# A change to a kernel

A Trainium2 kernel in raw Bass. Each change is traced through the code before it is run; then its result is given, and at the end why.

## The inputs

From the reference program:

~~~python
kernel_name = 'mk_adj_preln_d1_adj_256_b18c82'
_drawn_inputs = setup_inputs
def setup_inputs(seed: int = 0):
    np.random.seed(seed)
    _w = jnp.asarray
    def _rec_inputs():
        import jax
        import jax.numpy as jnp
        _gk = jax.random.key(seed)
        x = -0.000929 + 1 * jax.random.normal(jax.random.fold_in(_gk, 1), (8192, 256), jnp.float32)
        _w = (1.0 + jnp.arange(8192, dtype=jnp.float32)) ** -0.5
        _w = _w / _w.mean()
        _pij = jnp.clip(0.00195312 * _w[:, None] * _w[None, :], 0.0, 1.0)
        _a = jax.random.uniform(jax.random.fold_in(_gk, 2), (8192, 8192)) < _pij
        _a = jnp.logical_or(_a, jnp.eye(8192, dtype=bool))
        _af = _a.astype(jnp.float32)
        _af = _af * jax.random.uniform(jax.random.fold_in(_gk, 3), (8192, 8192), jnp.float32, 0.05, 1)
        adj = _af
        return x, adj
    x, adj = _rec_inputs()
    def _L0_gnn_setup():
        import jax, jax.numpy as jnp
        import numpy as np
        N = 4096
        IN = 256
        H = 8
        D = 32
        ALPHA = 0.2
        key = jax.random.key(seed)
        ks = jax.random.split(key, 9)
        xav = lambda k, sh: jax.random.normal(k, sh, jnp.float32) * np.float32(np.sqrt(2.0 / (sh[0] + sh[-1])))
        return {'x': jax.random.normal(ks[0], (N, IN), jnp.float32), 'adj_matrix': jax.random.uniform(ks[1], (N, N), jnp.float32), 'W': xav(ks[2], (H * D, IN)), 'We': xav(ks[3], (H, 1)), 'be': jnp.zeros((H,), jnp.float32), 'a_src': xav(ks[4], (H, D)), 'a_dst': xav(ks[5], (H, D)), 'Wr': xav(ks[6], (H * D, IN)), 'br': jnp.zeros((H * D,), jnp.float32)}
    _L0_gnn_all = _L0_gnn_setup()
    _L0_gnn_in = {k: v for k, v in _L0_gnn_all.items() if k in ('W', 'We', 'be', 'a_src', 'a_dst', 'Wr', 'br', )}
    del _L0_gnn_all
    return {
        "x": x,
        "adj": adj,
        "L0_gnn_W": _L0_gnn_in["W"],
        "L0_gnn_We": _L0_gnn_in["We"],
        "L0_gnn_be": _L0_gnn_in["be"],
        "L0_gnn_a_src": _L0_gnn_in["a_src"],
        "L0_gnn_a_dst": _L0_gnn_in["a_dst"],
        "L0_gnn_Wr": _L0_gnn_in["Wr"],
        "L0_gnn_br": _L0_gnn_in["br"],
    }
def setup_inputs(seed=0):
    import zlib
    import numpy as np
    out = dict(_drawn_inputs(seed))
    spreads = {'L0_gnn_be': (0.0, 2.0), 'L0_gnn_br': (0.0, 0.1)}
    factors = {'L0_gnn_We': 2.95, 'L0_gnn_a_src': 2.996}
    for name, (base, spread) in spreads.items():
        noise = np.random.default_rng([zlib.crc32(name.encode()), seed]).standard_normal(out[name].shape)
        drawn = base * np.exp(spread * noise) if base else spread * noise
        out[name] = jnp.asarray(drawn.astype(out[name].dtype))
    for name, factor in factors.items():
        out[name] = (out[name] * factor).astype(out[name].dtype)
    return out
~~~

## The kernel

This version passes the check below. Parts that the changes do not touch are left out, as marked.

~~~python
from contextlib import ExitStack
import numpy as np
import concourse.bass as bass
from concourse import mybir
ALU = mybir.AluOpType
ACT = mybir.ActivationFunctionType
F32 = mybir.dt.float32
U32 = mybir.dt.uint32
I32 = mybir.dt.int32
AX_X = mybir.AxisListType.X
P = 128
N = 8192
IN = 256
H = 8
D = 32
HD = H * D
TILES = N // P
UNITS = TILES // 2
ROW = HD + H
ALPHA = 0.2
EPS = 1e-5
NEG = -1e30
# ... lines 23 to 33 stand in the diff
        bounds.append(max(bounds[-1] + 8, int(round(N * (s / n) ** 2))))
    return bounds
def gat_kernel(nc, x, adj, W, We, be, a_src, a_dst, Wr, br, out):
    table = nc.dram_tensor("table", (N + PAD, ROW), F32, kind="Internal").ap()
# ... lines 38 to 43 stand in the diff
            return ctx.enter_context(nc.semaphore(name))
        banks = ctx.enter_context(nc.psum_tensor("banks", [P, 8, 512], F32))
        ps_hnT = banks[:, 0:2, :].rearrange("p u (b n) -> p u b n", b=2)
        ps_hd = banks[:, 2:6, 0:ROW + H].rearrange("p (u b) n -> p u b n", u=2)
        ps_dst = banks[:, 2:6, 384:512].rearrange("p (u b) n -> p u b n", u=2)
        ps_res = banks[:, 6:8, :].rearrange("p u (b n) -> p u b n", b=2)
# ... lines 50 to 56 stand in the diff
        w_all = sb("w_all", [P, 2, 528])
        eps = sb("eps", [P, 1])
# ... lines 59 to 86 stand in the diff
        rsum = sb("rsum", [P, H])
        rinv = sb("rinv", [P, H])
        res_sb = sb("res_sb", [P, 2, HD])
        out_sb = sb("out_sb", [P, 2, HD])
        gflat = gath[:, :, :].rearrange("p k r -> p (k r)")
        at = [0]
# ... lines 93 to 108 left out
        assert at[0] <= GSLOTS * ROW
        bias_m = gflat[:, 0:N]
        dst_bc = gflat[:, N:2 * N]
# ... lines 112 to 141 stand in the diff
        @block.sync
        def _(sp):
            sp.dma_start(w_sb, W.rearrange("(q p) n -> p q n", p=P)).then_inc(S["w_in"], 16)
            sp.dma_start(wr_sb, Wr.rearrange("(q p) n -> p q n", p=P)).then_inc(S["w_in"], 16)
            sp.dma_start(brow[:, :], br.rearrange("(a n) -> a n", a=1)).then_inc(S["small_in"], 16)
            sp.dma_start(be_all[:, :], be.partition_broadcast(P)).then_inc(S["small_in"], 16)
            sp.dma_start(we_all[:, :], We.rearrange("h a -> (h a)").partition_broadcast(P)).then_inc(S["small_in"], 16)
            sp.wait_ge(S["blk_zero"], 1)
            for q in range(2):
                for r in range(4):
                    h = 4 * q + r
                    for o, a in ((0, a_dst), (H, a_src)):
                        sp.dma_start(a_blk[D * r:D * r + D, q, o + h:o + h + 1],
                                     a[h, :].rearrange("(d a) -> d a", a=1)).then_inc(S["blk_in"], 16)
            with sp.Fori(0, UNITS // 4) as i:
                for q in range(4):
# ... lines 158 to 187 stand in the diff
                    sp.dma_start(dres[:, :], resid[bass.ts(t, P), :]).then_inc(S["d_res"], 16)
                    with sp.Fori(0, H // 2) as hp:
                        for b in range(2):
                            g = n * H + hp * 2 + b
# ... lines 192 to 202 stand in the diff
            pool.memset(eps[:, :], EPS).then_inc(S["eps_set"], 1)
            pool.memset(a_blk, 0.0).then_inc(S["blk_zero"], 1)
            pool.memset(flags[:, :], 1.0).then_inc(S["flag_init"], 1)
            for n, base in seg_base.items():
                bounds = segments(n)
                for s in range(n):
                    last = pool.memset(base[:, 8 * s:8 * s + 8], float(bounds[s] + PAD))
            last.then_inc(S["base_set"], 1)
            pool.wait_ge(S["ones_set"], 1)
            pool.affine_select(out=ident[:, :], in_=ones[:, :], compare_op=ALU.is_equal, fill=0.0,
                               base=0, pattern=[[-1, P]], channel_multiplier=1).then_inc(S["ident_set"], 1)
            with pool.Fori(0, UNITS // 2) as i:
                for q in range(2):
                    u = 2 * i + q
                    pool.wait_ge(S["hd_copied"], u + 1)
                    pool.dma_start(by_unit(table[PAD:, :], u), hd_sb[:, q, :, 0:ROW]).then_inc(S[f"hd_out{q}"], 16)
# ... lines 219 to 225 left out
                    pool.wait_ge(S[f"{q}{b}"], 16 * (UNITS // 2))
            pool.memset(gflat, 0.0).then_inc(S["gath_zero"], 1)
# ... lines 228 to 262 stand in the diff
            for c in range(2):
                dve.wait_ge(S["wt_done"], c + 1)
                v.tensor_copy(w_all[:, c, 0:HD], ps_w[:, 0:HD])
                v.tensor_copy(w_all[:, c, 272:528], ps_w[:, HD:2 * HD])
                v.tensor_copy(w_all[:, c, HD:HD + 16], ps_w2[:, 0:16]).then_inc(S["wt_copied"], 1)
            dve.sem_inc(S["x_free"], 4)
            dve.wait_ge(S["small_in"], 48)
            def normalize(u, q):
                i = u // 4 if isinstance(u, int) else u >> 2
                dve.wait_ge(S[f"x_in{q}"], 16 * i + 16)
                for b in range(2):
                    last = v.bn_stats(stat[:, q, b, :], x_sb[:, q, b, :])
                last.then_inc(S["bn_done"], 1)
                hold(dve, S["bn_done"], u + 1)
                for b in range(2):
                    last = v.bn_aggr(mv[:, q, b, :], stat[:, q, b, :])
# ... lines 279 to 284 left out
                for b in range(2):
                    last = v.tensor_scalar(hn[:, q % 2, b, :], x_sb[:, q, b, :], mv[:, q, b, 0:1],
                                           rstd[:, q, b:b + 1], ALU.subtract, ALU.mult)
                last.then_inc(S["hn_done"], 1)
            def add_biases(u, q):
# ... lines 290 to 299 left out
                dve.sem_inc(S["x_free"], 1)
# ... lines 301 to 308 left out
            for u in range(UNITS - 2, UNITS):
                add_biases(u, u % 4)
# ... lines 311 to 342 stand in the diff
                vb = val8[:, 0:VN].bitcast(U32)
                v.scalar_tensor_tensor(out=key_lo[:, 0:VN], in0=vb, scalar=LOW, in1=idx8[:, 0:VN],
# ... lines 345 to 410 stand in the diff
                                ).then_inc(S["z_ready"], 1)
                dve.wait_ge(S["exped"], c + 1)
                v.tensor_reduce(rsum[:, :], prob[:, 0:K * H].rearrange("p (k h) -> p h k", h=H), AX_X, ALU.add
                                ).then_inc(S["summed_p"], 1)
                dve.wait_ge(S["summed_p"], c + 1)
                v.reciprocal(rinv[:, :], rsum[:, :]).then_inc(S["recip"], 1)
                dve.wait_ge(S["recip"], c + 1)
                prv = prob[:, 0:K * H].rearrange("p (k h) -> p k h", h=H)
# ... lines 419 to 454 stand in the diff
                    hold(dve, S["d_mask"], n + 1)
                    def finish(g, h, b):
# ... lines 457 to 463 stand in the diff
                    def scores(g, h, b):
                        dve.wait_ge(S["d_dst"], g * 16 + 16)
                        dve.wait_ge(S["d_pv"], g + 1)
                        v.scalar_tensor_tensor(out=u_sb[b], in0=a_t, scalar=we_all[:, bass.ds(h, 1)], in1=dst_bc,
                                               op0=ALU.mult, op1=ALU.add).then_inc(S["d_u1"], 1)
                        hold(dve, S["d_u1"], g + 2)
                        v.tensor_tensor_reduce(u_sb[b], u_sb[b], bias_m, 1.0, -3e38, ALU.add, ALU.max,
                                               umax[:, b:b + 1]).then_inc(S["d_u2"], 1)
                        dve.wait_ge(S["d_u2"], g + 1)
                        v.tensor_tensor(ushift[:, b:b + 1], umax[:, b:b + 1],
                                        s_all[:, bass.ds(t, 1), bass.ds(h, 1)].rearrange("p a h -> p (a h)"),
                                        ALU.add).then_inc(S["d_m1"], 1)
                        dve.wait_ge(S["d_m1"], g + 1)
# ... lines 477 to 499 left out
                    leak(G + 7, 7, 1)
# ... lines 501 to 506 stand in the diff
            act.wait_ge(S["eps_set"], 1)
# ... lines 508 to 513 left out
            def copies(u, q):
                act.wait_ge(S["proj_done"], u + 1)
                if not isinstance(u, int) or u >= 2:
                    half = u // 2 if isinstance(u, int) else u >> 1
                    act.wait_ge(S[f"hd_out{q % 2}"], half * 16)
# ... lines 519 to 539 left out
            for b in range(2):
# ... lines 541 to 583 stand in the diff
                        s.activation(u_sb[b], u_sb[b], ACT.Identity,
                                     bias=s_all[:, bass.ds(t, 1), bass.ds(h, 1)].rearrange("p a h -> p (a h)")
                                     ).then_inc(S["d_src"], 1)
                    def head(g, h, b, last):
                        act.wait_ge(S["d_leak"], g + 1)
                        s.activation(u_sb[b], u_sb[b], ACT.Exp, bias=nmax[:, b:b + 1],
                                     accum_out=uden[:, b:b + 1]).then_inc(S["d_exp"], 1)
                        for q in range(16):
                            if q == 10 and not last:
                                add_source(g + 1, h + 1, 1 - b)
# ... lines 594 to 599 stand in the diff
                        for b in range(2):
                            head(G + hp * 2 + b, hp * 2 + b, b, False)
# ... lines 602 to 604 left out
                    act.dma_start(out[bass.ts(t, P), :], dout[:, :]).then_inc(S["d_out"], 16)
# ... lines 606 to 611 stand in the diff
            pe.wait_ge(S["ident_set"], 1)
            pe.wait_ge(S["w_in"], 32)
            pe.wait_ge(S["blk_in"], 16 * 16)
            for c in range(2):
# ... lines 616 to 620 left out
                for q in range(2):
                    last = m.matmul(ps_w2[:, 0:16], w_sb[:, q, c * P:(c + 1) * P], a_blk[:, q, :],
# ... lines 623 to 626 left out
            def turn(u, q):
                pe.wait_ge(S["hn_done"], u + 1)
                for b in range(2):
                    for c in range(2):
                        last = m.transpose(ps_hnT[:, q % 2, b, c * P:(c + 1) * P],
                                           hn[:, q % 2, b, c * P:(c + 1) * P], ident[:, :])
                last.then_inc(S["hnT_ps"], 1)
            def maps(u, q):
# ... lines 635 to 639 left out
                for b in range(2):
# ... lines 641 to 649 left out
                    last = m.matmul(ps_res[:, q, b, :], ones[0:1, :], brow[:, :], start=False, stop=True)
                last.then_inc(S["proj_done"], 1)
# ... lines 652 to 655 left out
            with pe.Fori(1, UNITS // 4) as i:
                for q in range(4):
# ... lines 658 to 676 stand in the diff
            m.matmul(ps_flag_row[0:1, 0:TILES], flagT[:, :], ident[0:TILES, 0:TILES], start=True, stop=True
                     ).then_inc(S["fl_row"], 1)
            pe.sem_inc(S["d_pv"], 2)
# ... lines 680 to 701 stand in the diff
                                for r in range(4):
                                    last = m.transpose(ps_pt[:, q % 2, r * P:(r + 1) * P],
                                                       u_sb[b][:, (4 * q + r) * P:(4 * q + r + 1) * P], ident[:, :])
                                last.then_inc(S["d_tr"], 1)
                                if q:
                                    weighted(q - 1)
# ... lines 708 to 714 stand in the diff
    import numpy as _np
# ... lines 716 to 720 left out
    for name in _INS:
        a = _np.ascontiguousarray(inputs[name])
        arrays[f"in_{name}_dram"] = a
        args.append(nc.dram_tensor(f"in_{name}_dram", a.shape, _mybir.dt.from_np(a.dtype), kind="ExternalInput").ap())
    for i, (shape, dtype) in enumerate(_OUTS):
        dt = _mybir.dt.from_np(_np.dtype(dtype))
        args.append(nc.dram_tensor(f"out_{i}_dram", shape, dt, kind="ExternalOutput").ap())
# ... lines 728 to 731 left out
~~~

## The check

Each version is built for the chip and then run in the instruction-level simulator with its race detector on. The run must end, and the outputs must be finite and agree with the reference within bounds. A version can fail by a data race, a semaphore race, a deadlock, NaN or inf, wrong values, a read of memory that it has not written, or a refusal by the build. The simulator fills memory that was never written with NaN and refuses most reads of bytes that still belong to an earlier tile.

## Change 1, to the kernel above

~~~diff
--- before.py
+++ after.py
@@ -23,11 +23,34 @@
 PAD = 64
 JBITS = 17
 LOW = (1 << JBITS) - 1
-GSLOTS = 96
-FIRST = 2
-PHASES = [(2, 4, 64, 48), (4, 8, 56, 48), (8, 16, 40, 24), (16, 32, 32, 16), (32, 64, 24, 16)]
-KMAX = max(p[2] for p in PHASES)
+GSLOTS = 94
+FIRST = 1
+PHASES = [(1, 2, 75, 96), (2, 3, 63, 48), (3, 4, 60, 48), (4, 5, 52, 48), (5, 6, 46, 48), (6, 7, 44, 48),
+          (7, 8, 42, 48), (8, 16, 38, 24), (16, 24, 31, 16), (24, 32, 28, 16), (32, 56, 23, 16), (56, 64, 21, 16)]
+KMAX = 8 * (max(p[2] for p in PHASES) // 8 + 1)
 VMAX = 8 * max(p[3] for p in PHASES)
+ACT_SLOTS = 8
+GROUP = 8
+class Phase:
+    def __init__(self, spec, landed):
+        self.t0, self.t1, self.K, self.segs = spec
+        self.n = self.t1 - self.t0
+        self.c0 = self.t0 - FIRST
+        self.rounds = self.K // 8 + 1
+        self.single = self.K > GSLOTS // 2
+        self.landed = landed
+        self.loop = self.n > 1
+    def slot0(self, b):
+        return 0 if self.single else b * (GSLOTS // 2)
+def plan():
+    landed, phases = [0, 0], []
+    for spec in PHASES:
+        ph = Phase(spec, list(landed))
+        assert ph.n == 1 or ph.n % 2 == 0
+        for c in range(ph.c0, ph.c0 + ph.n):
+            landed[c % 2] += 16 * ph.K
+        phases.append(ph)
+    return phases
 def segments(n):
     bounds = [0]
     for s in range(1, n + 1):
@@ -38,6 +61,7 @@
     resid = nc.dram_tensor("resid", (N, HD), F32, kind="Internal").ap()
     dst_rows = nc.dram_tensor("dst_rows", (H, N), F32, kind="Internal").ap()
     with ExitStack() as ctx:
+        phases = plan()
         def sb(name, shape, dt=F32):
             return ctx.enter_context(nc.sbuf_tensor(name, shape, dt))
         def sem(name):
@@ -50,7 +74,8 @@
         ps_w, ps_w2 = banks[:, 6, :], banks[:, 7, :]
         ps_sum = banks[:, 0:2, 0:HD]
         ps_pt = banks[:, 2:4, :]
-        ps_out = banks[:, 4:6, 0:D]
+        ps_acc = banks[0:D, 4:6, 0:P]
+        ps_out = banks[:, 4:6, 256:256 + D]
         ps_flag, ps_flag_row = banks[:, 6, :], banks[:, 7, :]
         ident = sb("ident", [P, P])
         ones = sb("ones", [P, P])
@@ -59,28 +84,24 @@
         brow = sb("brow", [1, HD])
         be_all = sb("be_all", [P, H])
         we_all = sb("we_all", [P, H])
-        seg_base = {n: sb(f"seg_base{n}", [P, n * 8]) for n in sorted({p[3] for p in PHASES})}
+        seg_base = {n: sb(f"seg_base{n}", [P, n * 8]) for n in sorted({ph.segs for ph in phases})}
         s_all = sb("s_all", [P, TILES, H])
         flags = sb("flags", [P, TILES])
         flagT = sb("flagT", [TILES, 1])
         flag_row = sb("flag_row", [1, TILES], I32)
+        group_row = sb("group_row", [1, TILES // GROUP], I32)
         adj_sb = sb("adj_sb", [P, 2, N])
         gath = sb("gath", [P, GSLOTS, ROW])
-        val8 = sb("val8", [P, VMAX])
-        idx8 = sb("idx8", [P, VMAX], U32)
-        jpad = sb("jpad", [P, VMAX], U32)
-        key_lo = sb("key_lo", [P, VMAX], U32)
-        key_hi = sb("key_hi", [P, VMAX], U32)
-        slot_lo = sb("slot_lo", [P, KMAX], U32)
-        slot_hi = sb("slot_hi", [P, KMAX], U32)
-        jcol = sb("jcol", [P, KMAX], U32)
-        far = sb("far", [P, KMAX])
+        work = sb("work", [P, 5 * VMAX + 4 * KMAX])
+        val8, idx8, jpad, key_lo, key_hi = (work[:, i * VMAX:(i + 1) * VMAX] for i in range(5))
+        idx8, jpad, key_lo, key_hi = (w.bitcast(U32) for w in (idx8, jpad, key_lo, key_hi))
+        slot_lo, slot_hi, jcol, far = (work[:, 5 * VMAX + i * KMAX:5 * VMAX + (i + 1) * KMAX] for i in range(4))
+        slot_lo, slot_hi, jcol = (w.bitcast(U32) for w in (slot_lo, slot_hi, jcol))
         offs = sb("offs", [P, 2, KMAX], U32)
-        aval = sb("aval", [P, KMAX], U32)
+        aval = sb("aval", [P, 2, KMAX], U32)
         ahi = sb("ahi", [P, KMAX], U32)
-        off_mask = sb("off_mask", [P, KMAX])
+        off_mask = sb("off_mask", [P, 2, KMAX])
         pre = sb("pre", [P, 2, KMAX * H])
-        z = sb("z", [P, KMAX * H])
         prob = sb("prob", [P, KMAX * H])
         flag8 = sb("flag8", [P, 1])
         rmax = sb("rmax", [P, H])
@@ -112,30 +133,43 @@
         u_sb = [adj_sb[:, 1, :], gflat[:, 2 * N:3 * N]]
         a_t = adj_sb[:, 0, :]
         pt_sb = pre[:, :, 0:512]
-        h_sb = sb("h_sb", [P, TILES * D])
+        ot_sb = sb("ot_sb", [D, 2, P])
+        h_sb = [work[:, 0:TILES * D], work[:, TILES * D:2 * TILES * D]]
         umax = sb("umax", [P, 2])
         ushift = sb("ushift", [P, 2])
         uleak = sb("uleak", [P, 2])
         nmax = sb("nmax", [P, 2])
         uden = sb("uden", [P, 2])
         urec = sb("urec", [P, 2])
-        dres = sb("dres", [P, HD])
-        dout = sb("dout", [P, HD])
+        dres = prob[:, 0:HD]
+        dout = prob[:, HD:2 * HD]
         S = {n: sem(n) for n in (
             "ones_set", "held", "ident_set", "blk_zero", "blk_in", "w_in", "small_in", "wt_done", "wt_copied",
             "x_in0", "x_in1", "x_in2", "x_in3", "x_free", "bn_done", "mv_done", "sd_done", "eps_set", "rstd_done", "hn_done", "hnT_ps", "hnT_done",
             "proj_done", "hd_copied", "dst_copied", "s_done", "res_done",
             "hd_out0", "hd_out1", "res_out0", "res_out1", "dst_out0", "dst_out1", "gath_zero", "pad_out", "base_set",
             "adj_in0", "adj_in1", "maxed", "scanned", "jadd", "jshift", "keyed", "masked_keys", "sorted_",
-            "dec1", "dec2", "dec3", "decoded", "az1", "az2", "pre_done", "offs_ready", "flag_a", "flag_b",
+            "dec1", "dec2", "decoded", "az1", "az2", "pre_done", "flag_a", "flag_b",
             "gath_in0", "gath_in1", "z1", "z2", "z3", "z_ready", "exped", "summed_p", "recip", "normed",
             "weighted", "tile_sum", "out_copied", "out_st0", "out_st1", "res_in0", "res_in1",
-            "fl_t", "fl_max", "fl_row", "fl_ready", "flag_init",
-            "d_adj", "d_free", "d_mask", "d_dst", "d_h", "d_u1", "d_u2", "d_m1", "d_m2", "d_m", "d_leak", "d_src", "d_exp",
+            "fl_t", "fl_max", "fl_row", "fl_ready", "gr_ready", "act_weighted", "flag_init",
+            "d_adj", "d_free", "d_mask", "d_dst", "d_h0", "d_h1", "d_acc", "d_ot", "d_oT", "d_u1", "d_u2", "d_m1", "d_m2", "d_m", "d_leak", "d_src", "d_exp",
             "d_tr", "d_ev", "d_used", "d_pv", "d_rec", "d_fin", "d_res", "d_out")}
         def hold(eng, semaphore, value):
             eng.wait_ge(semaphore, value)
             eng.sem_inc(S["held"], 1)
+        def flagged_tiles(eng, body):
+            with eng.Fori(0, TILES // GROUP) as gr:
+                some = eng.value_load(group_row[0:1, bass.ds(gr, 1)], min_val=0, max_val=1)
+                with eng.If(some > 0):
+                    with eng.Fori(0, GROUP) as r:
+                        t = gr * GROUP + r
+                        flag = eng.value_load(flag_row[0:1, bass.ds(t, 1)], min_val=0, max_val=1)
+                        with eng.If(flag > 0):
+                            body(eng, t)
+        def dve_parts(K):
+            n = K - ACT_SLOTS
+            return [(0, (n + 1) // 2), ((n + 1) // 2, n)]
         load_adj = lambda t: adj[bass.ts(t, P), :]
         by_unit = lambda a, u: a[bass.ts(u, 2 * P), :].rearrange("(b p) n -> p b n", p=P)
         block = ctx.enter_context(nc.Block())
@@ -158,30 +192,25 @@
                     u = 4 * i + q
                     sp.wait_ge(S["x_free"], u + 1)
                     sp.dma_start(x_sb[:, q, :, :], by_unit(x, u)).then_inc(S[f"x_in{q}"], 16)
-            c = 0
-            for t0, t1, K, NS in PHASES:
-                def load(t, c, b):
+            for ph in phases:
+                def load(j):
+                    t, c = j + ph.t0, j + ph.c0
+                    b = (ph.c0 + (j if isinstance(j, int) else parity)) % 2
+                    if not isinstance(c, int) or c >= 2:
+                        sp.wait_ge(S["scanned"], c - 1)
                     sp.dma_start(adj_sb[:, b, :], load_adj(t)).then_inc(S[f"adj_in{b}"], 16)
-                if t0 == FIRST:
-                    for t in range(t0, t1):
-                        if c >= 2:
-                            sp.wait_ge(S["scanned"], c - 1)
-                        load(t, c, t % 2)
-                        c += 1
+                if not ph.loop:
+                    load(0)
                 else:
-                    with sp.Fori(0, (t1 - t0) // 2) as i:
-                        for b in range(2):
-                            sp.wait_ge(S["scanned"], 2 * i + (c + b - 1))
-                            load(2 * i + (t0 + b), c, b)
-                    c += t1 - t0
+                    with sp.Fori(0, ph.n // 2) as i:
+                        for parity in range(2):
+                            load(2 * i + parity)
             sp.sem_inc(S["d_free"], 1)
             sp.sem_inc(S["d_u1"], 1)
             done = sp.alloc_register("dense_sp")
             sp.reg_mov(done, 0)
-            sp.wait_ge(S["fl_ready"], 1)
-            with sp.Fori(0, TILES) as t:
-                flag = sp.value_load(flag_row[0:1, bass.ds(t, 1)], min_val=0, max_val=1)
-                with sp.If(flag > 0):
+            sp.wait_ge(S["gr_ready"], 1)
+            def dense_tile(sp, t):
                     n = sp.snap(done)
                     sp.wait_ge(S["d_free"], n + 1)
                     sp.dma_start(a_t, load_adj(t)).then_inc(S["d_adj"], 16)
@@ -192,11 +221,12 @@
                             h = hp * 2 + b
                             sp.wait_ge(S["d_u1"], g + 1)
                             sp.dma_start(dst_bc, dst_rows[bass.ds(h, 1), :].partition_broadcast(P)[:, 0, :]).then_inc(S["d_dst"], 16)
-                            sp.wait_ge(S["d_pv"], g + 2)
-                            sp.dma_start(h_sb[:, :].rearrange("p (c d) -> p c d", d=D),
+                            sp.wait_ge(S["d_pv"], g + 1)
+                            sp.dma_start(h_sb[b][:, :].rearrange("p (c d) -> p c d", d=D),
                                          table[PAD:, :].rearrange("(c p) r -> p c r", p=P)[:, :, bass.ts(h, D)]
-                                         ).then_inc(S["d_h"], 16)
+                                         ).then_inc(S[f"d_h{b}"], 16)
                     sp.reg_add(done, done, 1)
+            flagged_tiles(sp, dense_tile)
         @block.gpsimd
         def _(pool):
             pool.memset(ones[:, :], 1.0).then_inc(S["ones_set"], 1)
@@ -228,35 +258,37 @@
             pool.wait_ge(S["gath_zero"], 1)
             pool.dma_start(table[0:PAD, :], gath[0:PAD, 0, :]).then_inc(S["pad_out"], 16)
             pool.wait_ge(S["pad_out"], 16)
-            c = 0
-            single = False
-            for t0, t1, K, NS in PHASES:
-                if single and K <= GSLOTS // 2:
-                    pool.wait_ge(S["tile_sum"], c)
-                single = K > GSLOTS // 2
-                def gather(i):
-                    for b in range(2):
-                        if not isinstance(i, int) or c + b:
-                            pool.wait_ge(S["tile_sum"], 2 * i + (c + b - (0 if single else 1)))
-                        hold(pool, S["offs_ready"], 2 * i + (c + b + 1))
-                        g0 = 0 if single else b * (GSLOTS // 2)
-                        for k in range(K):
-                            pool.indirect_dma_start(
-                                gath[:, g0 + k, :], None, table[:, :],
-                                bass.IndirectOffsetOnAxis(ap=offs[:, b, k:k + 1], axis=0),
-                                bounds_check=N + PAD - 1, oob_is_err=False).then_inc(S[f"gath_in{b}"], 16)
-                if t1 - t0 == 2:
-                    gather(0)
+            def gather(ph, j, b, after_single):
+                c, t, K = j + ph.c0, j + ph.t0, ph.K
+                pool.wait_ge(S["decoded"], c + 1)
+                pv = pre[:, b, 0:K * H].rearrange("p (k h) -> p k h", h=H)
+                g = nc.gpsimd
+                g.tensor_tensor(pv, aval[:, b, 0:K].bitcast(F32).unsqueeze(2).to_broadcast([P, K, H]),
+                                we_all[:, :].unsqueeze(1).to_broadcast([P, K, H]), ALU.mult).then_inc(S["az1"], 1)
+                pool.wait_ge(S["az1"], c + 1)
+                g.tensor_tensor(pv, pv, s_all[:, bass.ds(t, 1), :].to_broadcast([P, K, H]), ALU.add
+                                ).then_inc(S["az2"], 1)
+                pool.wait_ge(S["az2"], c + 1)
+                g.tensor_tensor(pv, pv, off_mask[:, b, 0:K].unsqueeze(2).to_broadcast([P, K, H]), ALU.add
+                                ).then_inc(S["pre_done"], 1)
+                behind = 0 if ph.single or after_single else 1
+                if not isinstance(c, int) or c - behind > 0:
+                    hold(pool, S["tile_sum"], c - behind)
+                for k in range(K):
+                    pool.indirect_dma_start(
+                        gath[:, ph.slot0(b) + k, :], None, table[:, :],
+                        bass.IndirectOffsetOnAxis(ap=offs[:, b, k:k + 1], axis=0),
+                        bounds_check=N + PAD - 1, oob_is_err=False).then_inc(S[f"gath_in{b}"], 16)
+            was_single = [False, False]
+            for ph in phases:
+                if not ph.loop:
+                    gather(ph, 0, ph.c0 % 2, was_single[1])
                 else:
-                    with pool.Fori(0, (t1 - t0) // 2) as i:
-                        gather(i)
-                c += t1 - t0
-        def gather_counts():
-            base, at = [], 0
-            for t0, t1, K, NS in PHASES:
-                base.append(at)
-                at += (t1 - t0) // 2 * 16 * K
-            return base
+                    assert not any(was_single) and not ph.single
+                    with pool.Fori(0, ph.n // 2) as i:
+                        for q in range(2):
+                            gather(ph, 2 * i + q, (ph.c0 + q) % 2, False)
+                was_single = [was_single[1], ph.single]
         @block.vector
         def _(dve):
             v = nc.vector
@@ -311,32 +343,35 @@
             dve.wait_ge(S["base_set"], 1)
             dve.wait_ge(S["flag_init"], 1)
             dve.wait_ge(S["s_done"], UNITS)
-            bases = gather_counts()
-            rounds_before = []
-            r = 0
-            for t0, t1, K, NS in PHASES:
-                rounds_before.append(r)
-                r += (t1 - t0) * (2 * (K // 8))
-            def scan(ph, j, b):
-                t0, t1, K, NS = PHASES[ph]
-                c = j + (t0 - FIRST)
-                VN = 8 * NS
-                bounds = segments(NS)
-                hold(dve, S[f"adj_in{b}"], (c // 2 if isinstance(c, int) else c >> 1) * 16 + 16)
+            sorted_before, r = [], 0
+            for ph in phases:
+                sorted_before.append(r)
+                r += ph.n * 2 * ph.rounds
+            def halved(c):
+                return c // 2 if isinstance(c, int) else c >> 1
+            def scan(p, j, b):
+                ph = phases[p]
+                c, t, K, R = j + ph.c0, j + ph.t0, ph.K, ph.rounds
+                VN = 8 * ph.segs
+                bounds = segments(ph.segs)
+                hold(dve, S[f"adj_in{b}"], halved(c) * 16 + 16)
                 a = adj_sb[:, b, :]
-                for s in range(NS):
+                for s in range(ph.segs):
                     last = v.max(val8[:, 8 * s:8 * s + 8], a[:, bounds[s]:bounds[s + 1]])
                 last.then_inc(S["maxed"], 1)
                 hold(dve, S["maxed"], c + 1)
-                for s in range(NS):
+                for s in range(ph.segs):
                     last = v.max_index(idx8[:, 8 * s:8 * s + 8], val8[:, 8 * s:8 * s + 8],
                                        a[:, bounds[s]:bounds[s + 1]])
                 last.then_inc(S["scanned"], 1)
                 v.tensor_reduce(flag8[:, :], val8[:, 0:VN].rearrange("p (s e) -> p s e", e=8)[:, :, 7],
                                 AX_X, ALU.max).then_inc(S["flag_a"], 1)
                 dve.wait_ge(S["scanned"], c + 1)
-                v.tensor_tensor(jpad[:, 0:VN], idx8[:, 0:VN], seg_base[NS][:, :], ALU.add).then_inc(S["jadd"], 1)
+                v.tensor_tensor(jpad[:, 0:VN], idx8[:, 0:VN], seg_base[ph.segs][:, :], ALU.add).then_inc(S["jadd"], 1)
                 dve.wait_ge(S["jadd"], c + 1)
+                v.scalar_tensor_tensor(out=jpad[:, 0:VN], in0=val8[:, 0:VN], scalar=0.0, in1=jpad[:, 0:VN],
+                                       op0=ALU.is_gt, op1=ALU.mult).then_inc(S["masked_keys"], 1)
+                dve.wait_ge(S["masked_keys"], c + 1)
                 v.tensor_scalar(idx8[:, 0:VN], jpad[:, 0:VN], JBITS, None, ALU.logical_shift_left
                                 ).then_inc(S["jshift"], 1)
                 dve.wait_ge(S["jshift"], c + 1)
@@ -345,66 +380,51 @@
                                        op0=ALU.bitwise_and, op1=ALU.bitwise_or)
                 v.scalar_tensor_tensor(out=key_hi[:, 0:VN], in0=vb, scalar=JBITS, in1=idx8[:, 0:VN],
                                        op0=ALU.logical_shift_right, op1=ALU.bitwise_or).then_inc(S["keyed"], 1)
-                dve.wait_ge(S["keyed"], c + 1)
+                hold(dve, S["keyed"], c + 1)
                 kl, kh = key_lo[:, 0:VN].bitcast(F32), key_hi[:, 0:VN].bitcast(F32)
-                for k in (kl, kh):
-                    last = v.scalar_tensor_tensor(out=k, in0=val8[:, 0:VN], scalar=0.0, in1=k,
-                                                  op0=ALU.is_gt, op1=ALU.mult)
-                last.then_inc(S["masked_keys"], 1)
-                hold(dve, S["masked_keys"], c + 1)
-                sl, sh = slot_lo[:, 0:K].bitcast(F32), slot_hi[:, 0:K].bitcast(F32)
-                R = K // 8
+                sl, sh = slot_lo[:, 0:8 * R].bitcast(F32), slot_hi[:, 0:8 * R].bitcast(F32)
                 for q in range(R):
                     s8 = slice(8 * q, 8 * q + 8)
                     v.max(sl[:, s8], kl)
                     v.max(sh[:, s8], kh).then_inc(S["sorted_"], 1)
-                    hold(dve, S["sorted_"], j * (2 * R) + (rounds_before[ph] + 2 * q + 1))
+                    hold(dve, S["sorted_"], j * (2 * R) + (sorted_before[p] + 2 * q + 1))
                     if q < R - 1:
                         v.match_replace(kl, sl[:, s8], kl, 0.0)
                         v.match_replace(kh, sh[:, s8], kh, 0.0).then_inc(S["sorted_"], 1)
                     else:
                         v.tensor_scalar(jcol[:, 0:K], slot_lo[:, 0:K], JBITS, None, ALU.logical_shift_right
                                         ).then_inc(S["sorted_"], 1)
-                    hold(dve, S["sorted_"], j * (2 * R) + (rounds_before[ph] + 2 * q + 2))
+                    hold(dve, S["sorted_"], j * (2 * R) + (sorted_before[p] + 2 * q + 2))
                 v.tensor_scalar(far[:, 0:K], jcol[:, 0:K], 1.0, float(2 * N), ALU.is_lt, ALU.mult)
-                v.tensor_scalar(off_mask[:, 0:K], jcol[:, 0:K], 1.0, NEG, ALU.is_lt, ALU.mult).then_inc(S["dec1"], 1)
-                dve.wait_ge(S["dec1"], c + 1)
-                if ph > 0 or not isinstance(j, int) or j >= 2:
-                    pass
-                v.tensor_tensor(offs[:, b, 0:K], jcol[:, 0:K], far[:, 0:K], ALU.add).then_inc(S["offs_ready"], 1)
+                v.tensor_scalar(off_mask[:, b, 0:K], jcol[:, 0:K], 1.0, NEG, ALU.is_lt, ALU.mult
+                                ).then_inc(S["dec1"], 1)
                 v.tensor_scalar(ahi[:, 0:K], slot_hi[:, 0:K], JBITS, 0x7FFFFFFF, ALU.logical_shift_left,
                                 ALU.bitwise_and).then_inc(S["dec2"], 1)
+                dve.wait_ge(S["dec1"], c + 1)
+                v.tensor_tensor(offs[:, b, 0:K], jcol[:, 0:K], far[:, 0:K], ALU.add)
                 dve.wait_ge(S["dec2"], c + 1)
-                v.scalar_tensor_tensor(out=aval[:, 0:K], in0=slot_lo[:, 0:K], scalar=LOW, in1=ahi[:, 0:K],
-                                       op0=ALU.bitwise_and, op1=ALU.bitwise_or).then_inc(S["dec3"], 1)
+                v.scalar_tensor_tensor(out=aval[:, b, 0:K], in0=slot_lo[:, 0:K], scalar=LOW, in1=ahi[:, 0:K],
+                                       op0=ALU.bitwise_and, op1=ALU.bitwise_or).then_inc(S["decoded"], 1)
                 dve.wait_ge(S["flag_a"], c + 1)
-                t = j + t0
-                v.tensor_tensor(flags[:, bass.ds(t, 1)], flag8[:, :], sl[:, K - 1:K], ALU.max
+                v.tensor_tensor(flags[:, bass.ds(t, 1)], flag8[:, :], sl[:, K:K + 1], ALU.max
                                 ).then_inc(S["flag_b"], 1)
-                dve.wait_ge(S["dec3"], c + 1)
-                pv = pre[:, b, 0:K * H].rearrange("p (k h) -> p k h", h=H)
-                v.tensor_tensor(pv, aval[:, 0:K].bitcast(F32).unsqueeze(2).to_broadcast([P, K, H]),
-                                we_all[:, :].unsqueeze(1).to_broadcast([P, K, H]), ALU.mult).then_inc(S["az1"], 1)
-                dve.wait_ge(S["az1"], c + 1)
-                v.tensor_tensor(pv, pv, s_all[:, bass.ds(t, 1), :].to_broadcast([P, K, H]), ALU.add).then_inc(S["az2"], 1)
-                dve.wait_ge(S["az2"], c + 1)
-                v.tensor_tensor(pv, pv, off_mask[:, 0:K].unsqueeze(2).to_broadcast([P, K, H]), ALU.add
-                                ).then_inc(S["pre_done"], 1)
-            def edges(ph, j, b):
-                t0, t1, K, NS = PHASES[ph]
-                c = j + (t0 - FIRST)
-                g0 = 0 if K > GSLOTS // 2 else b * (GSLOTS // 2)
-                half = j // 2 if isinstance(j, int) else j >> 1
-                dve.wait_ge(S[f"gath_in{b}"], half * (16 * K) + (bases[ph] + 16 * K))
+            def edges(p, j, b):
+                ph = phases[p]
+                c, K, g0 = j + ph.c0, ph.K, ph.slot0(b)
+                if isinstance(j, int):
+                    turn = (j - (b - ph.c0) % 2) // 2
+                else:
+                    turn = j >> 1
+                dve.wait_ge(S[f"gath_in{b}"], turn * (16 * K) + (ph.landed[b] + 16 * K))
                 dve.wait_ge(S["pre_done"], c + 1)
-                zv = z[:, 0:K * H].rearrange("p (k h) -> p k h", h=H)
-                v.tensor_tensor(zv, pre[:, b, 0:K * H].rearrange("p (k h) -> p k h", h=H),
-                                gath[:, g0:g0 + K, HD:ROW], ALU.add).then_inc(S["z1"], 1)
+                z = pre[:, b, 0:K * H]
+                zv = z.rearrange("p (k h) -> p k h", h=H)
+                v.tensor_tensor(zv, zv, gath[:, g0:g0 + K, HD:ROW], ALU.add).then_inc(S["z1"], 1)
                 dve.wait_ge(S["z1"], c + 1)
-                v.scalar_tensor_tensor(out=z[:, 0:K * H], in0=z[:, 0:K * H], scalar=ALPHA, in1=z[:, 0:K * H],
+                v.scalar_tensor_tensor(out=z, in0=z, scalar=ALPHA, in1=z,
                                        op0=ALU.mult, op1=ALU.max).then_inc(S["z2"], 1)
                 dve.wait_ge(S["z2"], c + 1)
-                zh = z[:, 0:K * H].rearrange("p (k h) -> p h k", h=H)
+                zh = z.rearrange("p (k h) -> p h k", h=H)
                 v.tensor_reduce(rmax[:, :], zh, AX_X, ALU.max).then_inc(S["z3"], 1)
                 dve.wait_ge(S["z3"], c + 1)
                 v.tensor_tensor(zv, zv, rmax[:, :].unsqueeze(1).to_broadcast([P, K, H]), ALU.subtract
@@ -419,36 +439,35 @@
                 v.tensor_tensor(prv, prv, rinv[:, :].unsqueeze(1).to_broadcast([P, K, H]), ALU.mult
                                 ).then_inc(S["normed"], 1)
                 dve.wait_ge(S["normed"], c + 1)
-                for q in range(2):
-                    ks = K // 2
-                    gv = gath[:, g0 + q * ks:g0 + (q + 1) * ks, 0:HD].rearrange("p k (h d) -> p k h d", d=D)
-                    pb = prob[:, q * ks * H:(q + 1) * ks * H].rearrange("p (k h) -> p k h", h=H)
-                    v.tensor_tensor(gv, gv, pb.unsqueeze(3).to_broadcast([P, ks, H, D]), ALU.mult
+                for lo, hi in dve_parts(K):
+                    gv = gath[:, g0 + lo:g0 + hi, 0:HD].rearrange("p k (h d) -> p k h d", d=D)
+                    pb = prob[:, lo * H:hi * H].rearrange("p (k h) -> p k h", h=H)
+                    v.tensor_tensor(gv, gv, pb.unsqueeze(3).to_broadcast([P, hi - lo, H, D]), ALU.mult
                                     ).then_inc(S["weighted"], 1)
+            par = lambda ph, q: (ph.c0 + q) % 2
             scan(0, 0, 0)
-            for ph, (t0, t1, K, NS) in enumerate(PHASES):
-                n = t1 - t0
-                if n > 2:
-                    with dve.Fori(0, n // 2 - 1) as i:
-                        scan(ph, 2 * i + 1, 1)
-                        edges(ph, 2 * i, 0)
-                        scan(ph, 2 * i + 2, 0)
-                        edges(ph, 2 * i + 1, 1)
-                scan(ph, n - 1, 1)
-                edges(ph, n - 2, 0)
-                if ph + 1 < len(PHASES):
-                    scan(ph + 1, 0, 0)
-                edges(ph, n - 1, 1)
+            for p, ph in enumerate(phases):
+                if ph.loop:
+                    with dve.Fori(0, ph.n // 2 - 1) as i:
+                        for q in range(2):
+                            scan(p, 2 * i + (q + 1), par(ph, q + 1))
+                            edges(p, 2 * i + q, par(ph, q))
+                    scan(p, ph.n - 1, par(ph, 1))
+                    edges(p, ph.n - 2, par(ph, 0))
+                if p + 1 < len(phases):
+                    scan(p + 1, 0, par(phases[p + 1], 0))
+                edges(p, ph.n - 1, par(ph, ph.n - 1))
             dve.wait_ge(S["fl_t"], 1)
             v.tensor_reduce(flagT[:, :], ps_flag[0:TILES, 0:P], AX_X, ALU.max).then_inc(S["fl_max"], 1)
             dve.wait_ge(S["fl_row"], 1)
             v.tensor_scalar(flag_row[:, :], ps_flag_row[0:1, 0:TILES], 0.0, None, ALU.is_gt).then_inc(S["fl_ready"], 1)
+            dve.wait_ge(S["fl_ready"], 1)
+            v.tensor_reduce(group_row[:, :], flag_row[:, :].rearrange("p (g r) -> p g r", r=GROUP), AX_X, ALU.max
+                            ).then_inc(S["gr_ready"], 1)
             done = dve.alloc_register("dense_dve")
             dve.reg_mov(done, 0)
-            dve.wait_ge(S["fl_ready"], 1)
-            with dve.Fori(0, TILES) as t:
-                flag = dve.value_load(flag_row[0:1, bass.ds(t, 1)], min_val=0, max_val=1)
-                with dve.If(flag > 0):
+            dve.wait_ge(S["gr_ready"], 1)
+            def dense_tile(dve, t):
                     n = dve.snap(done)
                     dve.wait_ge(S["d_adj"], n * 16 + 16)
                     v.tensor_scalar(bias_m, a_t, 0.0, NEG, ALU.is_le, ALU.mult).then_inc(S["d_mask"], 1)
@@ -457,7 +476,7 @@
                         dve.wait_ge(S["d_exp"], g + 1)
                         v.reciprocal(urec[:, b:b + 1], uden[:, b:b + 1]).then_inc(S["d_rec"], 1)
                         dve.wait_ge(S["d_rec"], g + 1)
-                        dve.wait_ge(S["d_pv"], g + 3)
+                        dve.wait_ge(S["d_oT"], g + 1)
                         v.scalar_tensor_tensor(out=dout[:, bass.ts(h, D)], in0=ps_out[:, b, :],
                                                scalar=urec[:, b:b + 1], in1=dres[:, bass.ts(h, D)],
                                                op0=ALU.mult, op1=ALU.add).then_inc(S["d_fin"], 1)
@@ -501,6 +520,7 @@
                     finish(G + 6, 6, 0)
                     finish(G + 7, 7, 1)
                     dve.reg_add(done, done, 1)
+            flagged_tiles(dve, dense_tile)
         @block.scalar
         def _(act):
             s = nc.scalar
@@ -541,43 +561,51 @@
                 act.wait_ge(S[f"res_out{b}"], 16 * (UNITS // 2))
             def load_res(t, b):
                 act.dma_start(res_sb[:, b, :], resid[bass.ts(t, P), :]).then_inc(S[f"res_in{b}"], 16)
-            def tile(ph, j, b, i):
-                t0, t1, K, NS = PHASES[ph]
-                c = j + (t0 - FIRST)
-                t = j + t0
-                c2 = i + (t0 - FIRST) // 2
+            def exps(p, j, b):
+                ph = phases[p]
+                c, K = j + ph.c0, ph.K
                 act.wait_ge(S["z_ready"], c + 1)
-                s.activation(prob[:, 0:K * H], z[:, 0:K * H], ACT.Exp).then_inc(S["exped"], 1)
+                s.activation(prob[:, 0:K * H], pre[:, b, 0:K * H], ACT.Exp).then_inc(S["exped"], 1)
+                act.wait_ge(S["normed"], c + 1)
+                for k in range(K - ACT_SLOTS, K):
+                    for h in range(H):
+                        g = gath[:, ph.slot0(b) + k, h * D:(h + 1) * D]
+                        last = s.activation(g, g, ACT.Copy, scale=prob[:, k * H + h:k * H + h + 1])
+                last.then_inc(S["act_weighted"], 1)
+            def store(p, j, b):
+                ph = phases[p]
+                c, t = j + ph.c0, j + ph.t0
                 act.wait_ge(S["tile_sum"], c + 1)
-                if not isinstance(c2, int) or c2:
-                    act.wait_ge(S[f"out_st{b}"], c2 * 16)
+                if not isinstance(c, int):
+                    act.wait_ge(S[f"out_st{b}"], (c >> 1) * 16)
+                elif c >= 2:
+                    act.wait_ge(S[f"out_st{b}"], c // 2 * 16)
                 s.activation(out_sb[:, b, :], ps_sum[:, b, :], ACT.Copy).then_inc(S["out_copied"], 1)
-                load_res(t + 2, b) if not (isinstance(t, int) and t + 2 >= TILES) else None
+                if not isinstance(t, int) or t + 2 < TILES:
+                    load_res(t + 2, b)
                 act.wait_ge(S["out_copied"], c + 1)
                 act.dma_start(out[bass.ts(t, P), :], out_sb[:, b, :]).then_inc(S[f"out_st{b}"], 16)
             load_res(FIRST, 0)
             load_res(FIRST + 1, 1)
-            for ph, (t0, t1, K, NS) in enumerate(PHASES):
-                pairs = (t1 - t0) // 2
-                body = pairs - 1 if t1 == TILES else pairs
-                if body == 1:
-                    tile(ph, 0, 0, 0)
-                    tile(ph, 1, 1, 0)
-                else:
-                    with act.Fori(0, body) as i:
-                        for b in range(2):
-                            tile(ph, 2 * i + b, b, i)
-                if t1 == TILES:
-                    for b in range(2):
-                        tile(ph, 2 * (pairs - 1) + b, b, pairs - 1)
+            par = lambda ph, q: (ph.c0 + q) % 2
+            exps(0, 0, 0)
+            for p, ph in enumerate(phases):
+                if ph.loop:
+                    with act.Fori(0, ph.n // 2 - 1) as i:
+                        for q in range(2):
+                            exps(p, 2 * i + (q + 1), par(ph, q + 1))
+                            store(p, 2 * i + q, par(ph, q))
+                    exps(p, ph.n - 1, par(ph, 1))
+                    store(p, ph.n - 2, par(ph, 0))
+                if p + 1 < len(phases):
+                    exps(p + 1, 0, par(phases[p + 1], 0))
+                store(p, ph.n - 1, par(ph, ph.n - 1))
             for b in range(2):
-                act.wait_ge(S[f"out_st{b}"], 16 * ((TILES - FIRST) // 2))
+                act.wait_ge(S[f"out_st{b}"], 16 * ((TILES - FIRST + 1 - b) // 2))
             done = act.alloc_register("dense_act")
             act.reg_mov(done, 0)
-            act.wait_ge(S["fl_ready"], 1)
-            with act.Fori(0, TILES) as t:
-                flag = act.value_load(flag_row[0:1, bass.ds(t, 1)], min_val=0, max_val=1)
-                with act.If(flag > 0):
+            act.wait_ge(S["gr_ready"], 1)
+            def dense_tile(act, t):
                     n = act.snap(done)
                     def add_source(g, h, b):
                         act.wait_ge(S["d_m"], g + 1)
@@ -594,6 +622,8 @@
                             act.wait_ge(S["d_tr"], g * 16 + (q + 1))
                             act.wait_ge(S["d_used"], g * 16 + (q + 1))
                             s.activation(pt_sb[:, q % 2, :], ps_pt[:, q % 2, :], ACT.Copy).then_inc(S["d_ev"], 1)
+                        act.wait_ge(S["d_acc"], g + 1)
+                        s.activation(ot_sb[:, b, :], ps_acc[:, b, :], ACT.Copy).then_inc(S["d_ot"], 1)
                     G = n * H
                     add_source(G, 0, 0)
                     with act.Fori(0, H // 2 - 1) as hp:
@@ -606,6 +636,7 @@
                     act.wait_ge(S["d_out"], n * 16 + 16)
                     act.sem_inc(S["d_free"], 1)
                     act.reg_add(done, done, 1)
+            flagged_tiles(act, dense_tile)
         @block.tensor
         def _(pe):
             m = nc.tensor
@@ -658,19 +689,26 @@
                     turn(4 * i + q, q)
                     maps(4 * i + (q - 1), (q - 1) % 4)
             maps(UNITS - 1, 3)
-            for ph, (t0, t1, K, NS) in enumerate(PHASES):
-                with pe.Fori(0, (t1 - t0) // 2) as i:
-                    for b in range(2):
-                        c = 2 * i + (b + t0 - FIRST)
-                        g0 = 0 if K > GSLOTS // 2 else b * (GSLOTS // 2)
-                        pe.wait_ge(S[f"res_in{b}"], i * 16 + 16 * ((t0 - FIRST) // 2 + 1))
-                        m.matmul(ps_sum[:, b, :], ident[:, :], res_sb[:, b, :], start=True, stop=False)
-                        for k in range(K):
-                            if k % (K // 2) == 0:
-                                pe.wait_ge(S["weighted"], c * 2 + (k // (K // 2) + 1))
-                            last = m.matmul(ps_sum[:, b, :], ident[:, :], gath[:, g0 + k, 0:HD],
-                                            start=False, stop=(k == K - 1))
-                        last.then_inc(S["tile_sum"], 1)
+            def tile_sums(ph, j, b):
+                c, K, g0 = j + ph.c0, ph.K, ph.slot0(b)
+                pe.wait_ge(S[f"res_in{b}"], (c // 2 if isinstance(c, int) else c >> 1) * 16 + 16)
+                m.matmul(ps_sum[:, b, :], ident[:, :], res_sb[:, b, :], start=True, stop=False)
+                for n, (lo, hi) in enumerate(dve_parts(K)):
+                    pe.wait_ge(S["weighted"], c * 2 + (n + 1))
+                    for k in range(lo, hi):
+                        m.matmul(ps_sum[:, b, :], ident[:, :], gath[:, g0 + k, 0:HD], start=False, stop=False)
+                pe.wait_ge(S["act_weighted"], c + 1)
+                for k in range(K - ACT_SLOTS, K):
+                    last = m.matmul(ps_sum[:, b, :], ident[:, :], gath[:, g0 + k, 0:HD],
+                                    start=False, stop=(k == K - 1))
+                last.then_inc(S["tile_sum"], 1)
+            for ph in phases:
+                if not ph.loop:
+                    tile_sums(ph, 0, ph.c0 % 2)
+                else:
+                    with pe.Fori(0, ph.n // 2) as i:
+                        for q in range(2):
+                            tile_sums(ph, 2 * i + q, (ph.c0 + q) % 2)
             pe.wait_ge(S["flag_b"], TILES - FIRST)
             m.transpose(ps_flag[0:TILES, 0:P], flags[:, :], ident[:, :]).then_inc(S["fl_t"], 1)
             pe.wait_ge(S["fl_max"], 1)
@@ -680,22 +718,20 @@
             pe.sem_inc(S["d_used"], 2)
             done = pe.alloc_register("dense_pe")
             pe.reg_mov(done, 0)
-            pe.wait_ge(S["fl_ready"], 1)
-            with pe.Fori(0, TILES) as t:
-                flag = pe.value_load(flag_row[0:1, bass.ds(t, 1)], min_val=0, max_val=1)
-                with pe.If(flag > 0):
+            pe.wait_ge(S["gr_ready"], 1)
+            def dense_tile(pe, t):
                     n = pe.snap(done)
                     with pe.Fori(0, H // 2) as hp:
                         for b in range(2):
                             g = n * H + hp * 2 + b
                             pe.wait_ge(S["d_exp"], g + 1)
-                            pe.wait_ge(S["d_h"], g * 16 + 16)
-                            hv = h_sb[:, :].rearrange("p (c d) -> p c d", d=D)
+                            pe.wait_ge(S[f"d_h{b}"], n * (16 * H // 2) + (hp * 16 + 16))
+                            hv = h_sb[b][:, :].rearrange("p (c d) -> p c d", d=D)
                             def weighted(q):
                                 pe.wait_ge(S["d_ev"], g * 16 + (q + 1))
                                 for r in range(4):
-                                    last = m.matmul(ps_out[:, b, :], pt_sb[:, q % 2, r * P:(r + 1) * P],
-                                                    hv[:, 4 * q + r, :], start=(q == 0 and r == 0),
+                                    last = m.matmul(ps_acc[:, b, :], hv[:, 4 * q + r, :],
+                                                    pt_sb[:, q % 2, r * P:(r + 1) * P], start=(q == 0 and r == 0),
                                                     stop=(q == 15 and r == 3))
                                 return last.then_inc(S["d_used"], 1)
                             for q in range(16):
@@ -708,7 +744,11 @@
                             weighted(15)
                             pe.wait_ge(S["d_used"], (g + 1) * 16 + 2)
                             pe.sem_inc(S["d_pv"], 1)
+                            pe.sem_inc(S["d_acc"], 1)
+                            hold(pe, S["d_ot"], g + 1)
+                            m.transpose(ps_out[:, b, :], ot_sb[:, b, :], ident[0:D, 0:D]).then_inc(S["d_oT"], 1)
                     pe.reg_add(done, done, 1)
+            flagged_tiles(pe, dense_tile)
 _INS = ["x", "adj", "L0_gnn_W", "L0_gnn_We", "L0_gnn_be", "L0_gnn_a_src", "L0_gnn_a_dst", "L0_gnn_Wr", "L0_gnn_br"]
 _OUTS = [((N, HD), "float32")]
 def kernel(**inputs):
~~~

### Trace

1. Hunks in order.
- Constants: `GSLOTS` 94, `FIRST` 1, twelve phases, `KMAX` = 8·(75//8+1) = 80, `VMAX` = 768, `plan()` with `landed`.
- PSUM: `ps_acc` = banks 4:6, partitions 0:32, columns 0:128; `ps_out` moves to columns 256:288 of those banks.
- SBUF: `group_row`, `work` (4160 columns) holding keys, slots and later `h_sb[0..1]`; `aval` and `off_mask` doubled; `z` removed; `ot_sb` new; `dres`, `dout` alias `prob`.
- Semaphores: `decoded`, `gr_ready`, `act_weighted`, `d_h0/1`, `d_acc`, `d_ot`, `d_oT`; `flagged_tiles`.
- SP: `adj` loads by parity of c; `h_sb[b]` load waits `d_pv` ≥ g+1.
- Pool: the three `pre` operations move here, ahead of the gathers.
- DVE: masking moves to `jpad`, one more sort round, `z` in place in `pre`.
- ACT: `exps` weights the last 8 slots; `store` is split off; `ot_sb` copy.
- PE: `tile_sums`; dense accumulation into `ps_acc`, then a transpose.

2. Space per partition, in bytes: `adj_sb` 65536, `gath` 94·264·4 = 99264, `work` 16640, `pre` 5120, `prob` 2560, `seg_base` (16+24+48+96)·32 = 5888, `s_all` 2048, `w_all` 4224, `res_sb` and `out_sb` 4096, `ident` and `ones` 1024, `brow` 1024, `ot_sb` 1024, `offs`, `aval`, `off_mask` 1920, `ahi` 320, flags about 550, small tiles about 200. The sum is about 211,440 against about 208 KiB. It fits narrowly. `gflat[:, 2N:3N]` needs 24576 of 24816 columns; `h_sb[1]` ends at 4096 of 4160.

3. Counts. Tile c=0 (K=75, b=0): `edges` has turn 0 and waits `gath_in0` ≥ 1200, the 75 gathers. c=1 (K=63, b=1): `landed[1]` = 0, wait 1008. c=2: `landed[0]` = 1200, wait 1200+960. Phase (8,16), c0=7: j=0 has b=1, j=7 has b=0 and turn (7−1)//2 = 3, its fourth visit. `out_st0` ends at 16·32 and `out_st1` at 16·31 for 63 tiles. These agree. Slots: K=52 is single, K=46 at b=0 uses 0..45, K=44 at b=1 uses 47..90, after `tile_sum` ≥ c because `was_single[1]` covers the preceding phase.

4. DVE order is scan(0), scan(1), edges(0), scan(2), edges(1). Can scan(c+2) overwrite `aval[b]` or `off_mask[b]` under Pool? `edges(c)` waits `pre_done` ≥ c+1 before scan(c+2), which closes it. `offs[:, b]` is read by the gathers of c, and `edges(c)` waits for their full `gath_in` count first. Closed by that wait.

5. Pool reads `off_mask`, `offs` and `aval` after `decoded` ≥ c+1. `decoded` rides on the `aval` instruction. `off_mask` carries `dec1`, which DVE waited for before. The `offs` write carries no increment and precedes the `aval` write on the same queue. The Trainium skill, "PSUM — Partial Sum Buffer", gives the VectorE queue as strict FIFO with updates fired on completion; the later increment is taken to cover it, with some doubt.

6. Does Pool's write of `pre[:, b]` for tile c+2 race the readers of tile c? `pre[b]` is now `z`, written by DVE in `edges(c)` and read by ACT: `s.activation(prob, pre[:, b, ...], Exp).then_inc(exped)`. Pool waits `decoded` ≥ c+3, raised in scan(c+2), after `edges(c)` waited `exped` ≥ c+1. The chain holds.

7. `prob` is single and now has a new reader, ACT's `scale=prob[:, k*H+h ...]`. Writers of the next tile:
- ACT's `Exp` of c+1 follows ACT's own reads of tile c in its queue, with `act.wait_ge(z_ready, c+2)` between. No wait on `act_weighted` ≥ c+1 precedes it: ACT order is exps(c), store(c−1), exps(c+1). store(c−1) waits `tile_sum` ≥ c and `out_copied` ≥ c. For c ≥ 1 the `out_copied` wait is on an ACT instruction issued after the scaling of c, so that scaling is behind it.
- For c=0 the order is exps(0), exps(1) with no store between. The overwrite is a same-engine write after a read. Is it ordered elsewhere? `z_ready` ≥ 2 needs `gath_in1` ≥ 1008; gather(1) is single, so it holds on `tile_sum` ≥ 1, and PE waits `act_weighted` ≥ 1 before raising that. Closed through PE.
- DVE's weighting reads of `prob(c)` precede `z_ready` of c+1 on DVE's queue, with `z1`..`z3` waits between. DVE's normalising write of c+1 follows `exped`.

8. Deadlock? ACT: exps(1) precedes store(0). exps(1) needs `tile_sum` ≥ 1, which needs `res_in0` ≥ 16, from `load_res(FIRST, 0)`, and `act_weighted` 1. Both come earlier. tile_sums(2) needs `res_in0` ≥ 32, from store(0), which precedes exps(2). gather(2) needs `tile_sum` ≥ 2, needing `res_in1` ≥ 16, preloaded. gather(3) needs `tile_sum` ≥ 3; exps(3) comes after store(1) and store(0). In general exps(c+1) needs `tile_sum` ≥ c+1 at most, needing the residual from store(c−2). No cycle forms.

9. `ps_sum[b]` and `res_sb[b]`: store(c) issues the copy, then `load_res(t+2, b)`, then waits `out_copied`. PE's start matmul of c+2 waits only `res_in`. Is the copy finished when the DMA lands? Nothing printed waits on `out_copied` on PE at that point, and the first matmul comes before the `weighted` wait. The order rests on the DMA being issued from ACT's queue behind the copy, and the Trainium skill does not say that a DMA issue waits for the earlier activation to complete. These lines stood in the same order in `tile`, yet the gap stays a possible race. `res_sb[b]` itself is free after `tile_sum` ≥ c+1.

10. Keys. Empty entries now have `jpad` = 0, `val8` = 0, key 0; `jcol` = 0 gives `far` and the mask. The flag reads `sl[:, K]`, written since 8R > K (80 > 75, 24 > 23). Overflowing tiles go to the dense path; tile 0 keeps flag 1.0 from the memset. `segments(96)` keeps widths ≥ 8 and ends at max(previous+8, 8192) = 8192.

11. Dense path, g=0: SP loads `h_sb[0]` at `d_pv` ≥ 1, `h_sb[1]` at ≥ 2, both met by the preload of 2. g=2 needs 3, raised after head 0's matmuls finish. `d_h{b}` waits are 64n+16hp+16. `work`, `prob` and `pre` are reused after `gr_ready`, which descends from `flag_b` ≥ 63, the last scan; `group_row` is reduced on DVE after the last `edges`. But ACT's last scaling reads of `prob` columns 104..167 overlap `dres`. SP's DMA waits `gr_ready`, which descends from PE's `fl_t` transpose, issued after PE waited `act_weighted` ≥ 63. Closed.

12. Banks 4, 5. PE accumulates in `ps_acc[b]`, waits `d_used`, raises `d_acc`; ACT copies; PE holds on `d_ot`, then transposes into `ps_out[b]`, shape [128,32] from [32,128]. `finish(g)` reads after `d_oT` ≥ g+1. Do head g+2's matmuls into the same bank, quadrant 0, wait for `finish(g)`? No wait on `d_fin` stands in lines 680 to 701; the old accumulation into `ps_out[b]` had none at the same place either, and that kernel passes. `ot_sb[b]` for g+2 is written after `d_acc` ≥ g+3, two heads after its transpose.

13. Does the copy block DVE and ACT? ACT waits `d_acc` ≥ g+1 at the end of head g, after all 16 `d_ev`, which is all PE needs. `scores(g)` waits `d_pv` ≥ g+1 and `add_source(g+1)` sits at q=10; neither printed line needs `d_oT` of g. `sem_inc(d_acc)` follows a completed wait. The DVE ordering of `finish` is left out.

14. No fault certain on every schedule appears. Possible ones, in order: the unincremented `offs` write read by Pool's DMAs, ordered only by `decoded` on the following instruction; the `ps_sum` gap of step 9; a refusal over the narrow space or over `to_broadcast` operands with a register slice on GpSimd. The riskiest new access is `prob` read by ACT as scale, closed by `pe.wait_ge(S["act_weighted"], c + 1)` and `out_copied`. The forecast is a pass, with moderate confidence.

Verdict before the run: it passes the check (chance of passing: 62 in 100).

### Result

The version failed with a data race.

~~~text
PsumBankConflict: PSUM bank conflict (core 0): PE WRITE(banks) and the earlier Activation READ(banks) both use PSUM bank 0, partitions 0-31, and nothing orders them: the earlier instruction is Activation instruction #261 and engine PE is only synchronized with Activation instructions through #260.
Prior Instruction I-7776 : ACT Activation wait:S[tile_sum]>=1 out=[dt.float32@out_sb_set:[[512, 128], [1, 256]]] in=[dt.float32@banks_set:[[4096, 128], [1, 256]], 0, 1, 0] func=ActivationFunctionType.Copy  update:S[out_copied]++1
Current Instruction I-10705 :  PE Matmult wait:S[res_in0]>=32 out=[dt.float32@banks_set:[[4096, 128], [1, 256]]] in=[dt.float32@res_sb_set:[[512, 128], [1, 256]], dt.float32@ident_set:[[128, 128], [1, 128]]] start_tensor_calc=True stop_tensor_calc=False tile_size=(128, 128) tile_position=(0, 0) 
~~~

## Trying a fix

Step 9 found this fault. Activation #261 is the `out_copied` copy of tile 0. The PE write at `res_in0` >= 32 starts tile 2. Moving `exps(c+1)` before `store(c)` removed the older chain, so the residual load must follow the `out_copied` wait.

~~~diff
--- before.py
+++ after.py
@@ -582,7 +582,7 @@
                     act.wait_ge(S[f"out_st{b}"], c // 2 * 16)
                 s.activation(out_sb[:, b, :], ps_sum[:, b, :], ACT.Copy).then_inc(S["out_copied"], 1)
+                act.wait_ge(S["out_copied"], c + 1)
                 if not isinstance(t, int) or t + 2 < TILES:
                     load_res(t + 2, b)
-                act.wait_ge(S["out_copied"], c + 1)
                 act.dma_start(out[bass.ts(t, P), :], out_sb[:, b, :]).then_inc(S[f"out_st{b}"], 16)
             load_res(FIRST, 0)
~~~

The load of tile c+2's residual is issued only after the copy of tile c has completed, so PE's existing `res_in` wait orders the start matmul behind that read of its bank. No count, space or semaphore changes, and the copy depends on nothing from that load, so no cycle arises. The remaining risk is a fault hidden behind this one, most likely in the dense path or in the semaphore ordering of later phases. Chance of passing: 77 in 100.

The patched version passed the check.

The run confirms that the reordered load closes the race and that nothing else in the version trips the check; the patched version was not run on a chip. It is a cure: PE's `res_in` wait now descends from the completed copy. It gives up the overlap of the residual load with that copy. A wait on `out_copied` in `tile_sums`, ahead of the start matmul, would order the pair too.

## Why change 1 failed

The rule that decides is the one in the Trainium skill, "PSUM — Partial Sum Buffer": of two engines that access one bank and quadrant, the later access must be put by semaphore waits behind the completion of the earlier one. In the passing kernel ACT ran the `Exp` of c+1 only after waiting for `out_copied` ≥ c+1, and PE's `weighted` waits for c+1, which descend from that `exped`, preceded the start matmul of c+2.

On a chip only timing separates the pair; an overlap would raise a collision error and spoil the read, and whether one occurs is not run.

The trace in hindsight. Step 9 reached the exact pair and left it open: "These lines stood in the same order in `tile`, yet the gap stays a possible race." It did not ask what had ordered them before. The new order that step 7 wrote down, "exps(c), store(c−1), exps(c+1)", shows the link cut: PE finishes tile 1 knowing ACT only through `act_weighted` ≥ 2, which is raised ahead of the copy of tile 0.

Step 14's "No fault certain on every schedule appears" was false, since no semaphore chain joins copy 0 to the start matmul of c=2 on any schedule. It ranked the unincremented `offs` write first; the patched version keeps that line and the checker accepts it, which settles nothing about the chip.

In step 3, `was_single[1]` gives `tile_sum` ≥ c only for K=46; K=44 waits for c−1.

To carry over. When a change reorders stages on one engine, as with `exps(c+1)` moved ahead of `store(c)`, rebuild the semaphore chain for each reused PSUM bank or SBUF buffer even where the reading and writing lines are unchanged. A DMA issued behind a copy, with no wait on that copy or drain between, does not signal that the copy has completed.
